# A change to a kernel

A Trainium2 kernel in Tile. Each change is traced through the code before it is run; then its result is given, and at the end why.

## The inputs

From the reference program:

~~~python
kernel_name = 'mk_seq_preln_d1_jaxref_r4_c6da50'
_drawn_inputs = setup_inputs
def setup_inputs(seed: int=0):
    np.random.seed(seed)
    _w = jnp.asarray
    def _L0_attn_setup():
        import jax, jax.numpy as jnp
        import numpy as np
        B, T, D = (4, 1024, 256)
        HD = 64
        H = D // HD
        C = 64
        key = jax.random.key(seed)
        k1, k2, k3 = jax.random.split(key, 3)
        out = jax.random.normal(k1, (B, T, D), jnp.float32)
        W_write = jax.random.normal(k2, (D, D), jnp.float32) * 0.03
        W_read = jax.random.normal(k3, (D, D), jnp.float32) * 0.03
        decay = jnp.full((H,), 4.6, jnp.float32)
        log_alpha = jnp.log(jnp.full((H,), 0.03, jnp.float32))
        return {'out': out, 'W_write': W_write, 'W_read': W_read, 'decay': decay, 'log_alpha': log_alpha}
    _L0_attn_in = _L0_attn_setup()
    def _L0_ffn_setup():
        import jax, jax.numpy as jnp
        import numpy as np
        NUM_EXPERTS = 8
        TOP_K = 2
        key = jax.random.key(seed)
        ks = jax.random.split(key, 6)
        B, S, D, F = (2, 512, 256, 1024)
        E = NUM_EXPERTS
        sd = 1.0 / np.sqrt(D)
        sf = 1.0 / np.sqrt(F)
        return {'x': jax.random.normal(ks[0], (B, S, D), dtype=jnp.float32), 'gate_w': jax.random.normal(ks[1], (E, D), dtype=jnp.float32) * sd, 'w1': jax.random.uniform(ks[2], (F, E, D), dtype=jnp.float32, minval=-sd, maxval=sd), 'b1': jax.random.uniform(ks[3], (E, F), dtype=jnp.float32, minval=-sd, maxval=sd), 'w2': jax.random.uniform(ks[4], (D, E, F), dtype=jnp.float32, minval=-sf, maxval=sf), 'b2': jax.random.uniform(ks[5], (E, D), dtype=jnp.float32, minval=-sf, maxval=sf)}
    _L0_ffn_in = _L0_ffn_setup()
    _d = {'L0_attn_out': _L0_attn_in['out'], 'L0_attn_W_write': _L0_attn_in['W_write'], 'L0_attn_W_read': _L0_attn_in['W_read'], 'L0_attn_decay': _L0_attn_in['decay'], 'L0_attn_log_alpha': _L0_attn_in['log_alpha'], 'L0_ffn_gate_w': _L0_ffn_in['gate_w'], 'L0_ffn_w1': _L0_ffn_in['w1'], 'L0_ffn_b1': _L0_ffn_in['b1'], 'L0_ffn_w2': _L0_ffn_in['w2'], 'L0_ffn_b2': _L0_ffn_in['b2']}
    _x0 = _d['L0_attn_out']
    _d['L0_attn_out'] = jax.random.normal(jax.random.fold_in(jax.random.key(seed), 1), (2, 2048, 256), dtype=_x0.dtype)
    del _x0
    return _d
def setup_inputs(seed=0):
    import zlib
    import numpy as np
    out = dict(_drawn_inputs(seed))
    spreads = {'L0_attn_decay': (4.599999904632568, 0.2), 'L0_attn_log_alpha': (-3.5065579414367676, 0.2)}
    factors = {'L0_ffn_b1': 8.0, 'L0_ffn_b2': 8.0}
    for name, (base, spread) in spreads.items():
        noise = np.random.default_rng([zlib.crc32(name.encode()), seed]).standard_normal(out[name].shape)
        drawn = base * np.exp(spread * noise) if base else spread * noise
        out[name] = jnp.asarray(drawn.astype(out[name].dtype))
    for name, factor in factors.items():
        out[name] = (out[name] * factor).astype(out[name].dtype)
    return out
~~~

## The kernel

This version passes the check below.

~~~python
from contextlib import ExitStack
import concourse.bass as bass
import concourse.tile as tile
from concourse import mybir
from concourse.ap import dram_disjoint_views
from concourse.bass import IndirectOffsetOnAxis, ds
from concourse.masks import make_identity
from concourse._compat import with_exitstack
F32 = mybir.dt.float32
I32 = mybir.dt.int32
AF = mybir.ActivationFunctionType
ALU = mybir.AluOpType
AX = mybir.AxisListType
PSUM = bass.MemoryType.PSUM
ENG = mybir.EngineType
P = 128
B, T, D = 2, 2048, 256
H, HD = 4, 64
E, F = 8, 1024
N = B * T
NC = T // P
G = 4
NG = N // (G * P)
FC = F // P
SB = 256
HB = SB // 2
RB = N + HB
ROW = D + E + 1
DUMMY = E * RB
EPS = 1e-5
def full_by(q):
    return max(0, -(-(2 * G * P * (q + 1) - E * (SB - 1)) // SB))
EARLY = [full_by(q) - (full_by(q - 1) if q else 0) for q in range(NG - 1)]
NEARLY = sum(EARLY)
NHALF = (2 * N + E * (HB - 1)) // HB - 2 * NEARLY
NDBL = (NHALF - E) // 2
NSGL = NHALF - 2 * NDBL
NMAX = NHALF // 2
NTILE = NEARLY + NDBL + NSGL
@with_exitstack
def block_kernel(
    ctx: ExitStack,
    tc: tile.TileContext,
    x: bass.AP,
    wwT: bass.AP,
    wrT: bass.AP,
    wr: bass.AP,
    decay: bass.AP,
    log_alpha: bass.AP,
    gateT: bass.AP,
    w1: bass.AP,
    b1: bass.AP,
    w2: bass.AP,
    b2: bass.AP,
    out: bass.AP,
    slots: bass.AP,
):
    nc = tc.nc
    keep = ctx.enter_context(tc.tile_pool(name="keep", bufs=1))
    grp = ctx.enter_context(tc.tile_pool(name="grp", bufs=2))
    chk = ctx.enter_context(tc.tile_pool(name="chk", bufs=2))
    sml = ctx.enter_context(tc.tile_pool(name="sml", bufs=2))
    tok = ctx.enter_context(tc.tile_pool(name="tok", bufs=3))
    ps_t = ctx.enter_context(tc.tile_pool(name="ps_t", bufs=1, space=PSUM))
    ps_m = ctx.enter_context(tc.tile_pool(name="ps_m", bufs=3, space=PSUM))
    ps_s = ctx.enter_context(tc.tile_pool(name="ps_s", bufs=1, space=PSUM))
    ps_y = ctx.enter_context(tc.tile_pool(name="ps_y", bufs=1, space=PSUM))
    def one(shape, dt, name):
        return keep.tile(shape, dt, name=name)
    w2_sb = one([P, E, FC * D], F32, "w2_sb")
    b1_sb = one([P, E, FC], F32, "b1_sb")
    def load_x(p):
        xin = chk.tile([P, B, D], F32, tag="xin", name=f"xin_{p}", bufs=3)
        nc.sync.dma_start(xin, x.rearrange("b t d -> t b d")[p * P : (p + 1) * P])
        return xin
    ctx.enter_context(tc.manual_schedule(engines={ENG.PE, ENG.DVE, ENG.Activation, ENG.Pool, ENG.SP}))
    wwg = one([P, 2, D + E], F32, "wwg")
    wrg = one([P, 2, D + E], F32, "wrg")
    dec = one([P, 6], F32, "dec")
    lal = one([P, 2], F32, "lal")
    wr_sb = chk.tile([P, 2, D], F32, tag="A", name="wr_sb")
    xins = {0: load_x(0)}
    nc.scalar.dma_start(dec, decay)
    nc.scalar.dma_start(lal, log_alpha)
    nc.sync.dma_start(wwg[:, :, :D], wwT.rearrange("(c p) o -> p c o", p=P))
    nc.scalar.dma_start(wwg[:, :, D:], gateT.rearrange("(c p) e -> p c e", p=P))
    xins[1] = load_x(1)
    nc.scalar.dma_start(wrg[:, :, :D], wrT.rearrange("(c p) o -> p c o", p=P))
    nc.scalar.dma_start(wr_sb, wr.rearrange("(c p) o -> p c o", p=P))
    def iota(t, pattern, base, step):
        nc.gpsimd.iota(t, pattern, base=base, channel_multiplier=step, allow_small_or_imprecise_dtypes=True)
        return t
    ident = one([P, P], F32, "ident")
    make_identity(nc, ident)
    expo = one([P, G], F32, "expo")
    nc.gpsimd.memset(expo, -0.5)
    age = iota(one([P, P], F32, "age"), [[1, P]], -1, -1)
    pos = iota(one([P, P], F32, "pos"), [[1, P]], 0, 0)
    left = iota(one([P, 1], F32, "left"), [[0, 1]], P - 1, -1)
    neg = one([P, 6], F32, "neg")
    nc.vector.tensor_scalar(neg, dec, -1.0, None, ALU.mult)
    mag = one([P, 6], F32, "mag")
    nc.vector.tensor_tensor(mag, dec, neg, ALU.max)
    lg = one([P, 6], F32, "lg")
    nc.scalar.activation(lg, mag, AF.Exp, scale=-1.0)
    alpha = one([P, 2], F32, "alpha")
    nc.scalar.activation(alpha, lal, AF.Exp)
    nc.vector.tensor_scalar(neg, neg, 0.0, None, ALU.max)
    nc.vector.tensor_scalar(age, age, 0.0, None, ALU.max)
    def decays():
        nc.vector.tensor_scalar(lg, lg, 1.0, None, ALU.add)
        nc.scalar.activation(lg, lg, AF.Ln)
        yield
        nc.vector.tensor_tensor(lg, lg, neg, ALU.add)
        nc.vector.tensor_scalar(lg, lg, -1.0, None, ALU.mult)
        nc.vector.tensor_scalar(g_w, lg[:, 0:H], left, None, ALU.mult)
        for h in range(H):
            nc.scalar.activation(dmask[:, h % 2, h // 2, :], age, AF.Exp, scale=lg[:, h : h + 1])
        dmask4 = dmask.rearrange("p j g c -> p (j g) c")
        nc.gpsimd.affine_select(
            out=dmask4, in_=dmask4, pattern=[[0, H], [1, P]], compare_op=ALU.is_gt,
            fill=0.0, base=0, channel_multiplier=-1,
        )
        nc.scalar.activation(g_w, g_w, AF.Exp)
        nc.scalar.activation(g_c, lg[:, 4:6], AF.Exp, scale=float(P))
        for hh in range(2):
            nc.scalar.activation(g_p[:, hh, :], pos, AF.Exp, scale=lg[:, 4 + hh : 5 + hh])
        yield
    dmask = one([P, 2, 2, P], F32, "dmask")
    g_p = one([P, 2, P], F32, "g_p")
    g_w = one([P, H], F32, "g_w")
    g_c = one([P, 2], F32, "g_c")
    ones = one([P, P], F32, "ones")
    before = one([P, P], F32, "before")
    state = [one([P, 2, P], F32, f"state_{b}") for b in range(B)]
    pcol = one([P, 1], F32, "pcol")
    ebase, e_of, rank_e = one([P, E], F32, "ebase"), one([P, E], F32, "e_of"), one([P, E], F32, "rank_e")
    carry, taken = one([P, E], F32, "carry"), one([P, E], F32, "taken")
    jj = one([P, NMAX], F32, "jj")
    token = one([P, NC, B], F32, "token")
    base_e = one([P, G, E], F32, "base_e")
    def setup_rest():
        nc.gpsimd.memset(ones, 1.0)
        for b in range(B):
            nc.gpsimd.memset(state[b], 0.0)
        iota(pcol, [[0, 1]], 0, 1)
        for half in range(SB // P):
            empty = one([P, ROW], F32, f"empty_{half}")
            nc.gpsimd.memset(empty, 0.0)
            nc.gpsimd.tensor_scalar(empty[:, ROW - 1 : ROW], pcol, float(N + half * P), None, ALU.add)
            nc.scalar.dma_start(slots[DUMMY + half * P : DUMMY + (half + 1) * P, :], empty)
            nc.scalar.dma_start(out[N + half * P : N + (half + 1) * P, :], empty[:, :D])
            empties.append(empty)
        nc.gpsimd.memset(before, 1.0)
        nc.gpsimd.affine_select(
            out=before, in_=before, pattern=[[1, P]], compare_op=ALU.is_gt,
            fill=0.0, base=0, channel_multiplier=-1,
        )
        iota(ebase, [[RB, E]], 0, 0)
        iota(e_of, [[1, E]], 0, 0)
        iota(rank_e, [[-1, E]], E, 0)
        nc.gpsimd.tensor_copy(carry, ebase)
        nc.gpsimd.tensor_copy(taken, ebase)
        iota(jj, [[1, NMAX]], 0, 0)
        iota(token, [[P, NC], [T, B]], 0, 1)
        nc.gpsimd.memset(base_e, 2.718281828459045)
        nc.scalar.dma_start(b1_sb, b1)
    empties = []
    slot_views = iter(dram_disjoint_views(slots, 2 * N // P + E + NTILE))
    out_views = iter(dram_disjoint_views(out, NC + 2 * NTILE))
    def behind(ins, names):
        for name in names:
            tc.add_manual_dep(
                ins.ins, name, mybir.DependencyInfo(mybir.DependencyClass.Sync, mybir.DependencyReason.DATA),
                reason="rows in DRAM",
            )
        names.clear()
    def wide(t, k):
        return t.unsqueeze(2).to_broadcast([P, t.shape[1], k])
    def by_e(t, n):
        return t.unsqueeze(1).to_broadcast([P, n, t.shape[1]])
    def rstd_of(var, n, name):
        ve = sml.tile([P, n], F32, tag=f"ve{n}", name=f"ve_{name}")
        nc.vector.tensor_scalar(ve, var, EPS, None, ALU.add)
        r = sml.tile([P, n], F32, tag=f"rstd{n}", name=f"rstd_{name}")
        nc.gpsimd.tensor_tensor(r, ve, expo[:, :n], ALU.pow)
        return ve, r
    def shift_of(mean, r, n, name):
        nm = sml.tile([P, n], F32, tag=f"shift{n}", name=f"shift_{name}")
        nc.vector.scalar_tensor_tensor(nm, mean, -1.0, r, ALU.mult, ALU.mult)
        return nm
    gsum = one([P, E], F32, "gsum")
    ys, wks, yTs, x1s, ups, stats2, rgs, wkgs = {}, {}, {}, {}, {}, {}, {}, {}
    landing = []
    def group_tiles(q):
        if q not in x1s:
            x1s[q] = grp.tile([P, G, D + E], F32, tag="x1", name=f"x1_{q}")
            stats2[q] = grp.tile([P, G, 2], F32, tag="mv2", name=f"mv2_{q}")
        return x1s[q], stats2[q]
    def norm_stats(p):
        xin = xins[p]
        st = sml.tile([P, B, 6], F32, tag="st", name=f"st_{p}")
        mv = sml.tile([P, B, 2], F32, tag="mv", name=f"mv_{p}", bufs=3)
        for b in range(B):
            nc.vector.bn_stats(st[:, b, :], xin[:, b, :])
            nc.vector.bn_aggr(mv[:, b, :], st[:, b, :])
        ups[p] = (mv, *rstd_of(mv[:, :, 1], B, f"a{p}"))
    def norm(p):
        q, at = p // 2, 2 * (p % 2)
        xin = xins.pop(p)
        mv, ve, rstd = ups[p]
        shift = shift_of(mv[:, :, 0], rstd, B, f"a{p}")
        y = chk.tile([P, B, D], F32, tag="y", name=f"y_{p}", bufs=3)
        for b in range(B):
            nc.vector.tensor_scalar(
                y[:, b, :], xin[:, b, :], rstd[:, b : b + 1], shift[:, b : b + 1], ALU.mult, ALU.add
            )
        wk = chk.tile([P, B, D], F32, tag="wk", name=f"wk_{p}")
        if p == 0:
            nc.gpsimd.memset(wk[0:1, :, :], 0.0)
        else:
            nc.sync.dma_start(wk[0:1, :, :], ys[p - 1][127:128, :, :])
        nc.sync.dma_start(wk[1:113, :, :], y[0:112, :, :])
        nc.sync.dma_start(wk[113:128, :, :], y[112:127, :, :])
        ys[p], wks[p] = y, wk
        if p + 2 < NC:
            xins[p + 2] = load_x(p + 2)
        up = sml.tile([P, B], F32, tag="up", name=f"up_{p}")
        nc.vector.tensor_scalar(up, rstd, 1.0, None, ALU.add)
        x1, _ = group_tiles(q)
        for b in range(B):
            nc.scalar.activation(
                x1[:, at + b, :D], xin[:, b, :], AF.Identity, bias=shift[:, b : b + 1], scale=up[:, b : b + 1]
            )
    def gate_parts(p):
        mv, ve, rstd = ups[p]
        std1 = sml.tile([P, B], F32, tag="std1", name=f"std1_{p}", bufs=3)
        nc.vector.tensor_tensor(std1, ve, rstd, ALU.mult)
        nc.vector.tensor_scalar(std1, std1, 1.0, None, ALU.add)
        mg = sml.tile([P, B, E], F32, tag="mg", name=f"mg_{p}", bufs=3)
        nc.vector.tensor_tensor(mg, wide(mv[:, :, 0], E), by_e(gsum, B), ALU.mult)
        ups[p] = (std1, mg)
    def transposes(p):
        yT = chk.tile([P, B, 2, P + 1], F32, tag="yT", name=f"yT_{p}")
        pt = ps_t.tile([P, B, 2, P], F32, tag="pt", name=f"pt_{p}")
        for b in range(B):
            for c in range(2):
                nc.tensor.transpose(pt[:, b, c, :], ys[p][:, b, c * P : (c + 1) * P], ident)
        if p == 0:
            nc.gpsimd.memset(yT[:, :, :, 0:1], 0.0)
            nc.vector.tensor_copy(yT[:, :, :, 1:], pt)
        else:
            nc.scalar.copy(yT[:, :, :, 0:1], yTs[p - 1][:, :, :, P : P + 1])
            nc.scalar.copy(yT[:, :, :, 1:], pt)
        yTs[p] = yT
    def scaled(p):
        easy = nc.gpsimd if p < 4 else nc.vector
        if p < NC - 1:
            wkg = chk.tile([P, B, H, HD], F32, tag="wkg", name=f"wkg_{p}", bufs=1)
            for b in range(B):
                easy.tensor_tensor(
                    wkg[:, b], wks[p][:, b, :].rearrange("p (h d) -> p h d", h=H),
                    g_w.unsqueeze(2).to_broadcast([P, H, HD]), ALU.mult,
                )
            wkgs[p] = wkg.rearrange("p b h d -> p b (h d)")
        if p:
            rg = chk.tile([P, B, 2, P], F32, tag="rg", name=f"rg_{p}", bufs=1)
            for b in range(B):
                easy.tensor_tensor(rg[:, b], yTs[p][:, b, :, 1:], g_p, ALU.mult)
            rgs[p] = rg
    def attention(p):
        q, at = p // 2, 2 * (p % 2)
        first, last = p == 0, p == NC - 1
        x1, mv2 = group_tiles(q)
        yT = yTs[p]
        vs, As, rdTs = {}, {}, {}
        for b in range(B):
            keys, now = yT[:, b, :, 0:P], yT[:, b, :, 1:]
            pv = ps_m.tile([P, D + E], F32, tag="pm", name=f"pv_{p}_{b}")
            for c in range(2):
                nc.tensor.matmul(pv, lhsT=now[:, c, :], rhs=wwg[:, c, :], start=(c == 0), stop=(c == 1))
            pS = ps_s.tile([P, 2, 512], F32, tag="pS", name=f"pS_{p}_{b}")
            for hh in range(2):
                for j in range(2):
                    r = slice(j * HD, (j + 1) * HD)
                    nc.tensor.matmul(
                        pS[:, j, hh * P : (hh + 1) * P], lhsT=keys[r, hh, :], rhs=now[r, hh, :],
                        start=True, stop=True,
                    )
            v = chk.tile([P, D + E], F32, tag="v", name=f"v_{p}_{b}")
            nc.scalar.copy(v, pv)
            A = chk.tile([P, 2, 2, P], F32, tag="A", name=f"A_{p}_{b}")
            nc.vector.tensor_tensor(
                A.rearrange("p j g c -> p j (g c)"), pS[:, :, : 2 * P],
                dmask.rearrange("p j g c -> p j (g c)"), ALU.mult,
            )
            vs[b], As[b] = v, A
            if b == 1 and not last:
                norm_stats(p + 1)
            yield
        for b in range(B):
            v, A = vs[b], As[b]
            pR = ps_m.tile([P, 2, P], F32, tag="pm", name=f"pR_{p}_{b}")
            for hh in range(2):
                if not first:
                    nc.tensor.matmul(
                        pR[:, hh, :], lhsT=state[b][:, hh, :], rhs=rgs[p][:, b, hh, :], start=True, stop=False,
                    )
                for j in range(2):
                    hs = slice((2 * hh + j) * HD, (2 * hh + j + 1) * HD)
                    nc.tensor.matmul(
                        pR[j * HD : (j + 1) * HD, hh, :], lhsT=v[:, hs], rhs=A[:, j, hh, :],
                        start=first, stop=True,
                    )
            rdT = chk.tile([P, 2, P], F32, tag="rdT", name=f"rdT_{p}_{b}")
            nc.scalar.copy(rdT, pR)
            rdTs[b] = rdT
            if b == 0 and not last:
                norm(p + 1)
            if not last:
                pW = ps_m.tile([P, 2, P], F32, tag="pm", name=f"pW_{p}_{b}")
                for hh in range(2):
                    nc.tensor.matmul(
                        pW[:, hh, :], lhsT=wkgs[p][:, b, hh * P : (hh + 1) * P], rhs=v[:, hh * P : (hh + 1) * P],
                        start=True, stop=True,
                    )
                for hh in range(2):
                    for j in range(2):
                        r = slice(j * HD, (j + 1) * HD)
                        nc.vector.scalar_tensor_tensor(
                            state[b][r, hh, r], state[b][r, hh, r], g_c[r, hh : hh + 1], pW[r, hh, r],
                            ALU.mult, ALU.add,
                        )
            yield
        if not last:
            transposes(p + 1)
        gate_parts(p)
        std1, mg = ups.pop(p)
        for b in range(B):
            nc.vector.scalar_tensor_tensor(
                x1[:, at + b, D:], vs[b][:, D:], std1[:, b : b + 1], mg[:, b, :], ALU.mult, ALU.add
            )
        yield
        st2 = sml.tile([P, B, 6], F32, tag="st2", name=f"st2_{p}")
        for b in range(B):
            pO = ps_m.tile([P, D + E], F32, tag="pm", name=f"pO_{p}_{b}")
            for c in range(2):
                nc.tensor.matmul(pO, lhsT=rdTs[b][:, c, :], rhs=wrg[:, c, :], start=(c == 0), stop=(c == 1))
            nc.vector.tensor_tensor(x1[:, at + b, :], x1[:, at + b, :], pO, ALU.add)
            nc.vector.bn_stats(st2[:, b, :], x1[:, at + b, :D])
            nc.vector.bn_aggr(mv2[:, at + b, :], st2[:, b, :])
            if b == B - 1:
                rows = next(out_views)[:N].rearrange("(b t) d -> t b d", b=B)
                landing.append(nc.sync.dma_start(rows[p * P : (p + 1) * P], x1[:, at : at + B, :D]).ins.name)
                if not last:
                    scaled(p + 1)
            yield
    filled = []
    def to_slots(index, rows):
        filled.append(
            nc.gpsimd.indirect_dma_start(
                out=next(slot_views), out_offset=IndirectOffsetOnAxis(ap=index, axis=0), in_=rows, in_offset=None,
            ).ins.name
        )
    def route(q):
        x1, mv2 = x1s[q], stats2[q]
        _, rstd2 = rstd_of(mv2[:, :, 1], G, f"b{q}")
        yield
        pay = grp.tile([P, G, ROW], F32, tag="pay", name=f"pay_{q}", bufs=1)
        def mat(name):
            return sml.tile([P, G, E], F32, tag=name, name=f"{name}_{q}")
        def col(name):
            return sml.tile([P, G], F32, tag=name, name=f"{name}_{q}")
        pL, pr, mx = mat("pL"), mat("pr"), col("mx")
        nc.vector.tensor_tensor(pL, wide(mv2[:, :, 0], E), by_e(gsum, G), ALU.mult)
        nc.vector.tensor_tensor(pL, x1[:, :, D:], pL, ALU.subtract)
        nc.vector.tensor_tensor(pL, pL, wide(rstd2, E), ALU.mult)
        nc.vector.tensor_reduce(mx, pL, AX.X, ALU.max)
        nc.vector.tensor_tensor(pr, pL, wide(mx, E), ALU.subtract)
        nc.gpsimd.tensor_tensor(pr, base_e, pr, ALU.pow)
        shift2 = shift_of(mv2[:, :, 0], rstd2, G, f"b{q}")
        yield
        eq, oh0, oh1, ohs, sm = mat("eq"), mat("oh0"), mat("oh1"), mat("ohs"), col("sm")
        def pick(src, oh):
            nc.vector.tensor_tensor(eq, src, wide(mx, E), ALU.is_equal)
            nc.vector.tensor_tensor(eq, eq, by_e(rank_e, G), ALU.mult)
            nc.vector.tensor_reduce(sm, eq, AX.X, ALU.max)
            nc.vector.tensor_tensor(oh, by_e(rank_e, G), wide(sm, E), ALU.is_equal)
        def payload(i):
            nc.scalar.activation(
                pay[:, i, 0:D], x1[:, i, :D], AF.Identity, bias=shift2[:, i : i + 1], scale=rstd2[:, i : i + 1]
            )
        payload(0)
        pick(pL, oh0)
        yield
        payload(1)
        nc.vector.scalar_tensor_tensor(ohs, oh0, -1e30, pL, ALU.mult, ALU.add)
        nc.vector.tensor_reduce(mx, ohs, AX.X, ALU.max)
        pick(ohs, oh1)
        nc.vector.tensor_tensor(ohs, oh0, oh1, ALU.add)
        yield
        payload(2)
        pK = ps_m.tile([P, 2, G * E], F32, tag="pm", name=f"pK_{q}")
        nc.tensor.matmul(pK[:, 0, :], lhsT=before, rhs=ohs.rearrange("p g e -> p (g e)"), start=True, stop=True)
        nc.tensor.matmul(pK[:, 1, :], lhsT=ones, rhs=ohs.rearrange("p g e -> p (g e)"), start=True, stop=True)
        cnt = sml.tile([P, 2, G * E], F32, tag="cnt", name=f"cnt_{q}")
        nc.vector.tensor_copy(cnt, pK)
        yield
        payload(3)
        for i in range(G):
            es = slice(i * E, (i + 1) * E)
            nc.vector.tensor_tensor(cnt[:, 0, es], cnt[:, 0, es], carry, ALU.add)
            nc.vector.tensor_tensor(carry, carry, cnt[:, 1, es], ALU.add)
            if i == 1:
                yield
        yield
        nc.vector.tensor_reduce(sm, pr, AX.X, ALU.add)
        nc.vector.reciprocal(sm, sm)
        nc.vector.tensor_tensor(pr, pr, wide(sm, E), ALU.mult)
        nc.vector.tensor_tensor(pay[:, :, D : D + E], pr, ohs, ALU.mult)
        nc.vector.tensor_copy(
            pay[:, :, ROW - 1 : ROW], token[:, 2 * q : 2 * q + 2, :].rearrange("p c b -> p (c b)").unsqueeze(2)
        )
        yield
        at = cnt[:, 0, :].rearrange("p (g e) -> p g e", e=E)
        slot_i = sml.tile([P, 2, G], I32, tag="slot_i", name=f"slot_i_{q}")
        for k, oh in enumerate((oh0, oh1)):
            nc.vector.tensor_tensor(oh, oh, at, ALU.mult)
            slot = sml.tile([P, G], F32, tag=f"slot{k}", name=f"slot_{q}_{k}")
            nc.vector.tensor_reduce(slot, oh, AX.X, ALU.add)
            nc.vector.tensor_copy(slot_i[:, k, :], slot)
            yield
            for i in range(G):
                to_slots(slot_i[:, k, i : i + 1], pay[:, i, :])
                if i % 2:
                    yield
        yield from dispatch(q) if q < NG - 1 else dispatch_rest()
    tiles = []
    def whole(n_f, n, name):
        upto = sml.tile([P, E], F32, tag="upto", name=f"upto_{name}")
        nc.vector.tensor_copy(upto[:, 0:1], n_f[:, 0:1])
        for e in range(1, E):
            nc.vector.tensor_tensor(upto[:, e : e + 1], upto[:, e - 1 : e], n_f[:, e : e + 1], ALU.add)
        yield
        origin = sml.tile([P, E], F32, tag="origin", name=f"origin_{name}")
        nc.vector.tensor_tensor(origin, upto, n_f, ALU.subtract)
        nc.vector.scalar_tensor_tensor(origin, origin, -float(SB), taken, ALU.mult, ALU.add)
        tmp = sml.tile([P, n, E], F32, tag=f"tmp{n}", name=f"tmp_{name}", bufs=1)
        pick = sml.tile([P, n, E], F32, tag=f"pick{n}", name=f"pick_{name}", bufs=1)
        nc.vector.tensor_tensor(tmp, wide(jj[:, :n], E), by_e(upto, n), ALU.is_ge)
        ef = sml.tile([P, n], F32, tag=f"ef{n}", name=f"ef_{name}", bufs=1)
        nc.vector.tensor_reduce(ef, tmp, AX.X, ALU.add)
        nc.vector.tensor_tensor(pick, wide(ef, E), by_e(e_of, n), ALU.is_equal)
        yield
        nc.vector.tensor_tensor(tmp, pick, by_e(origin, n), ALU.mult)
        row = sml.tile([P, n], F32, tag=f"row{n}", name=f"row_{name}", bufs=1)
        nc.vector.tensor_reduce(row, tmp, AX.X, ALU.add)
        nc.vector.scalar_tensor_tensor(row, jj[:, :n], float(SB), row, ALU.mult, ALU.add)
        return ef, row, pick
    def dispatch(q):
        n = EARLY[q]
        if not n:
            return
        n_i = sml.tile([P, E], I32, tag="n_i", name=f"n_i_{q}")
        n_f = sml.tile([P, E], F32, tag="n_f", name=f"n_f_{q}")
        nc.vector.tensor_tensor(n_i, carry, taken, ALU.subtract)
        nc.vector.tensor_scalar(n_i, n_i, SB.bit_length() - 1, None, ALU.logical_shift_right)
        nc.vector.tensor_copy(n_f, n_i)
        yield
        ef, row, pick = yield from whole(n_f, n, str(q))
        t_e = one([P, n], I32, f"t_e_{q}")
        t_row = one([P, n], I32, f"t_row_{q}")
        hot = one([P, n, E], F32, f"hot_{q}")
        nc.vector.tensor_copy(t_row, row)
        nc.vector.tensor_copy(t_e, ef)
        yield
        nc.vector.tensor_copy(hot, pick)
        got = sml.tile([P, E], F32, tag="got", name=f"got_{q}")
        nc.vector.tensor_reduce(got, pick.rearrange("p n e -> p e n"), AX.X, ALU.add)
        nc.vector.scalar_tensor_tensor(taken, got, float(SB), taken, ALU.mult, ALU.add)
        tiles.extend((t_e[0:1, j : j + 1], t_row[0:1, j : j + 1], hot[:, j, :], 2) for j in range(n))
    def dispatch_rest():
        gap_i = one([P, E], I32, "gap_i")
        nc.vector.tensor_scalar(gap_i, carry, pcol, None, ALU.add)
        n_i, odd_i = one([P, E], I32, "n_i"), one([P, E], I32, "odd_i")
        n_f, odd = one([P, E], F32, "n_f"), one([P, E], F32, "odd")
        nc.vector.tensor_tensor(n_i, carry, taken, ALU.subtract)
        nc.vector.tensor_scalar(n_i, n_i, HB - 1, None, ALU.add)
        nc.vector.tensor_scalar(n_i, n_i, HB.bit_length() - 1, None, ALU.logical_shift_right)
        for e in range(E):
            to_slots(gap_i[:, e : e + 1], empties[0])
        yield
        nc.vector.tensor_scalar(odd_i, n_i, 1, None, ALU.bitwise_and)
        nc.vector.tensor_scalar(n_i, n_i, 1, None, ALU.logical_shift_right)
        nc.vector.tensor_copy(odd, odd_i)
        nc.vector.tensor_copy(n_f, n_i)
        yield
        ef, row, _ = yield from whole(n_f, NMAX, "rest")
        act = one([P, NMAX], F32, "act")
        nc.vector.tensor_scalar(act, ef, float(E), None, ALU.is_lt)
        yield
        NX = 2 * (NMAX - NDBL)
        NL = E + NX
        l_e, l_row, l_act = one([P, NL], F32, "l_e"), one([P, NL], F32, "l_row"), one([P, NL], F32, "l_act")
        nc.vector.tensor_copy(l_e[:, :E], e_of)
        nc.vector.scalar_tensor_tensor(l_row[:, :E], n_f, float(SB), taken, ALU.mult, ALU.add)
        nc.vector.tensor_copy(l_act[:, :E], odd)
        for half in range(2):
            to = slice(E + half, NL, 2)
            nc.vector.tensor_copy(l_e[:, to], ef[:, NDBL:])
            nc.vector.tensor_scalar(l_row[:, to], row[:, NDBL:], float(half * HB), None, ALU.add)
            nc.vector.tensor_copy(l_act[:, to], act[:, NDBL:])
        yield
        rank = one([P, NL], F32, "rank")
        nc.vector.tensor_copy(rank[:, 0:1], l_act[:, 0:1])
        for k in range(1, NL):
            nc.vector.tensor_tensor(rank[:, k : k + 1], rank[:, k - 1 : k], l_act[:, k : k + 1], ALU.add)
            if k % 6 == 0:
                yield
        nc.vector.tensor_tensor(rank, rank, l_act, ALU.mult)
        yield
        tmp_s, pick_s = one([P, NSGL, NL], F32, "tmp_s"), one([P, NSGL, NL], F32, "pick_s")
        j1 = one([P, NSGL], F32, "j1")
        nc.vector.tensor_scalar(j1, jj[:, :NSGL], 1.0, None, ALU.add)
        nc.vector.tensor_tensor(pick_s, wide(j1, NL), by_e(rank, NSGL), ALU.is_equal)
        NT = NDBL + NSGL
        t_e, t_row, t_act = one([P, NT], F32, "t_e"), one([P, NT], F32, "t_row"), one([P, NT], F32, "t_act")
        nc.vector.tensor_copy(t_act[:, :NDBL], act[:, :NDBL])
        nc.vector.tensor_copy(t_row[:, :NDBL], row[:, :NDBL])
        nc.vector.tensor_scalar(t_e[:, :NDBL], ef[:, :NDBL], float(E - 1), None, ALU.min)
        nc.vector.tensor_reduce(t_act[:, NDBL:], pick_s, AX.X, ALU.add)
        yield
        nc.vector.tensor_tensor(tmp_s, pick_s, by_e(l_row, NSGL), ALU.mult)
        nc.vector.tensor_reduce(t_row[:, NDBL:], tmp_s, AX.X, ALU.add)
        nc.vector.tensor_tensor(tmp_s, pick_s, by_e(l_e, NSGL), ALU.mult)
        nc.vector.tensor_reduce(t_e[:, NDBL:], tmp_s, AX.X, ALU.add)
        yield
        nc.vector.scalar_tensor_tensor(t_row, t_row, -float(DUMMY), t_act, ALU.add, ALU.mult)
        tile_e, tile_row = one([P, NT], I32, "tile_e"), one([P, NT], I32, "tile_row")
        nc.vector.tensor_scalar(tile_row, t_row, float(DUMMY), None, ALU.add)
        nc.vector.tensor_copy(tile_e, t_e)
        hot = one([P, NT, E], F32, "hot")
        nc.vector.tensor_tensor(hot, wide(t_e, E), by_e(e_of, NT), ALU.is_equal)
        tiles.extend(
            (tile_e[0:1, j : j + 1], tile_row[0:1, j : j + 1], hot[:, j, :], 2 if j < NDBL else 1)
            for j in range(NT)
        )
    got, ready = {}, {}
    stream = {"asked": 0, "piece": 0}
    due = []
    added = []
    def load(src, engine, most):
        _, (value,) = nc.values_load_multi_w_load_instructions(
            src, [engine], min_val=0, max_val=most, bass_reorder=False
        )
        return value
    def ask(t):
        e_at, row_at, _, nh = tiles[t]
        r0, ev = load(row_at, ENG.SP, DUMMY), load(e_at, ENG.SP, E - 1)
        xg = tok.tile([P, nh, ROW], F32, tag="xg", name=f"xg_{t}")
        behind(
            nc.sync.dma_start(xg, next(slot_views)[ds(r0, nh * P), :].rearrange("(s p) r -> p s r", p=P)), filled
        )
        b2c = tok.tile([P, D], F32, tag="b2c", name=f"b2c_{t}")
        nc.sync.dma_start(b2c, b2[ds(ev, 1), :].to_broadcast([P, D]))
        w1c = tok.tile([P, 2, F], F32, tag="w1c", name=f"w1c_{t}")
        nc.sync.dma_start(
            w1c.rearrange("p c f -> p (c f)"), w1.rearrange("e p n -> (e p) n")[ds(ev * P, P), :]
        )
        got[t] = (xg, b2c, w1c)
    def ask_on(upto):
        while stream["asked"] < min(upto, len(tiles)):
            ask(stream["asked"])
            stream["asked"] += 1
    def prepare(t):
        e_at, _, hot, nh = tiles[t]
        xg, b2c, w1c = got.pop(t)
        px = ps_t.tile([P, 2, nh * P], F32, tag="pt", name=f"px_{t}")
        for c in range(2):
            for s in range(nh):
                nc.tensor.transpose(px[:, c, s * P : (s + 1) * P], xg[:, s, c * P : (c + 1) * P], ident)
        xT = tok.tile([P, 2, nh * P], F32, tag="xT", name=f"xT_{t}", bufs=2)
        nc.vector.tensor_copy(xT, px)
        yield
        ev = load(e_at, ENG.DVE, E - 1)
        b1c = tok.tile([P, FC], F32, tag="b1c", name=f"b1c_{t}")
        nc.vector.tensor_copy(b1c.unsqueeze(1), b1_sb[:, ds(ev, 1), :])
        w2c = tok.tile([P, FC, D], F32, tag="w2c", name=f"w2c_{t}", bufs=2)
        nc.vector.tensor_copy(
            w2c.rearrange("p c d -> p (c d)").unsqueeze(1), w2_sb[:, ds(ev, 1), :]
        )
        yield
        cw = tok.tile([P, nh, E], F32, tag="cw", name=f"cw_{t}", bufs=2)
        nc.vector.tensor_tensor(cw, xg[:, :, D : D + E], by_e(hot, nh), ALU.mult)
        wt = tok.tile([P, nh], F32, tag="wt", name=f"wt_{t}")
        nc.vector.tensor_reduce(wt, cw, AX.X, ALU.add)
        dest = tok.tile([P, nh], I32, tag="dest", name=f"dest_{t}", bufs=6)
        nc.vector.tensor_copy(dest.unsqueeze(2), xg[:, :, ROW - 1 : ROW])
        ready[t] = dict(nh=nh, xT=xT, b1c=b1c, w1c=w1c, w2c=w2c, wt=wt, dest=dest, b2c=b2c)
    coming = []
    def second(t, fc, hT):
        r = ready[t]
        nh = r["nh"]
        if fc == 0:
            r["py"] = ps_y.tile([P, 2, 2 * D], F32, tag="py", name=f"py_{t}")
        for s in range(nh):
            nc.tensor.matmul(
                r["py"][:, s, :D], lhsT=hT[:, s * P : (s + 1) * P], rhs=r["w2c"][:, fc, :],
                start=(fc == 0), stop=(fc == FC - 1),
            )
        if fc == FC - 1:
            yo = tok.tile([P, nh, D], F32, tag="yo", name=f"yo_{t}")
            nc.vector.tensor_tensor(
                yo, r["py"][:, :nh, :D], r["b2c"].unsqueeze(1).to_broadcast([P, nh, D]), ALU.add
            )
            earlier = landing + added
            landing.clear()
            added.clear()
            for s in range(nh):
                nc.vector.tensor_scalar(yo[:, s, :], yo[:, s, :], r["wt"][:, s : s + 1], None, ALU.mult)
                add = nc.gpsimd.indirect_dma_start(
                    out=next(out_views), out_offset=IndirectOffsetOnAxis(ap=r["dest"][:, s : s + 1], axis=0),
                    in_=yo[:, s, :], in_offset=None, compute_op=ALU.add,
                )
                behind(add, earlier)
                added.append(add.ins.name)
            del ready[t]
    def piece():
        t, fc = divmod(stream["piece"], FC)
        if t >= len(tiles):
            return False
        if t not in ready:
            ask_on(t + 1)
            if not coming:
                coming.append(prepare(t))
            for _ in coming.pop():
                pass
        if fc == 1:
            ask_on(t + 3)
        if fc >= 4 and t + 1 < len(tiles) and t + 1 not in ready:
            ask_on(t + 2)
            if not coming:
                coming.append(prepare(t + 1))
            if next(coming[0], True):
                coming.pop()
        r = ready[t]
        ph = ps_m.tile([P, r["nh"] * P], F32, tag="pm", name=f"ph_{t}_{fc}")
        for c in range(2):
            nc.tensor.matmul(
                ph, lhsT=r["w1c"][:, c, fc * P : (fc + 1) * P], rhs=r["xT"][:, c, :],
                start=(c == 0), stop=(c == 1),
            )
        hT = tok.tile([P, r["nh"] * P], F32, tag="hT", name=f"hT_{t}_{fc}", bufs=5)
        nc.scalar.activation(hT, ph, AF.Gelu_apprx_tanh, bias=r["b1c"][:, fc : fc + 1])
        due.append((t, fc, hT))
        while len(due) > (3 if fc == 2 else 2):
            second(*due.pop(0))
        stream["piece"] += 1
        return True
    start = decays()
    norm_stats(0)
    next(start)
    norm(0)
    transposes(0)
    next(start)
    setup_rest()
    for c in range(2):
        nc.vector.tensor_scalar(wrg[:, c, :D], wrg[:, c, :D], alpha[:, c : c + 1], None, ALU.mult)
    scaled(0)
    def gate_products():
        pg = ps_m.tile([P, 3, E], F32, tag="pm", name="pg")
        for m in range(2):
            for c in range(2):
                nc.tensor.matmul(
                    pg[:, m, :], lhsT=wr_sb[:, c, m * P : (m + 1) * P], rhs=wwg[:, c, D:], start=(c == 0), stop=(c == 1)
                )
        for c in range(2):
            nc.tensor.matmul(pg[:, 2, :], lhsT=ones, rhs=wwg[:, c, D:], start=(c == 0), stop=(c == 1))
        for m in range(2):
            nc.vector.tensor_scalar(wrg[:, m, D:], pg[:, m, :], alpha[:, m : m + 1], None, ALU.mult)
        nc.vector.tensor_copy(gsum, pg[:, 2, :])
    gate_products()
    STEPS = 7
    routing = []
    def advance(n):
        for _ in range(n):
            if routing and next(routing[0], routing) is routing:
                routing.pop()
    def pieces_by(p, k):
        g = (p - 3) * STEPS + k - 3
        spans = [EARLY[0]] + list(EARLY[1:])
        total, n = 0, 0.0
        for e in spans:
            share = min(max(g + 1, 0), 2 * STEPS) / (2 * STEPS)
            n += e * FC * share
            g -= 2 * STEPS
        return int(n)
    for p in range(NC):
        if p < E // 2:
            for e in range(2 * p, 2 * p + 2):
                nc.scalar.dma_start(w2_sb[:, e, :], w2[e])
        if p % 2 == 0 and p:
            routing.append(route(p // 2 - 1))
        for k, _ in enumerate(attention(p)):
            todo = pieces_by(p, k) - stream["piece"]
            if todo <= 0:
                advance(4)
            for _ in range(todo):
                piece()
                advance(2)
        if p % 2 == 0:
            advance(99)
        ask_on(stream["piece"] // FC + 2)
    routing.append(route(NG - 1))
    while piece():
        advance(2)
    advance(99)
    while piece():
        pass
    while due:
        second(*due.pop(0))
def kernel(
    L0_attn_out, L0_attn_W_write, L0_attn_W_read, L0_attn_decay, L0_attn_log_alpha,
    L0_ffn_gate_w, L0_ffn_w1, L0_ffn_b1, L0_ffn_w2, L0_ffn_b2,
):
    import numpy as np
    import concourse.bacc as bacc
    from concourse.bass_utils import run_bass_kernel_spmd
    def by_pair(a):
        return np.repeat(np.asarray(a).reshape(2, 2).T, HD, axis=0)
    decay = np.asarray(L0_attn_decay)
    w1 = np.asarray(L0_ffn_w1).transpose(1, 2, 0).reshape(E, 2, P, F).transpose(0, 2, 1, 3)
    w2 = np.asarray(L0_ffn_w2).transpose(1, 2, 0).reshape(E, FC, P, D).transpose(0, 2, 1, 3)
    ins = {
        "x": L0_attn_out,
        "wwT": np.asarray(L0_attn_W_write).T,
        "wrT": np.asarray(L0_attn_W_read).T,
        "wr": L0_attn_W_read,
        "decay": np.concatenate([np.broadcast_to(decay, (P, H)), by_pair(decay)], axis=1),
        "log_alpha": by_pair(L0_attn_log_alpha),
        "gateT": np.asarray(L0_ffn_gate_w).T,
        "w1": w1.reshape(E, P, 2 * F),
        "b1": np.asarray(L0_ffn_b1).reshape(E, FC, P).transpose(2, 0, 1),
        "w2": w2.reshape(E, P, FC * D),
        "b2": L0_ffn_b2,
    }
    nc = bacc.Bacc("TRN2", target_bir_lowering=False, num_devices=1)
    arrays, args = {}, []
    for name, a in ins.items():
        a = np.ascontiguousarray(a)
        arrays[f"in_{name}"] = a
        args.append(nc.dram_tensor(f"in_{name}", a.shape, mybir.dt.from_np(a.dtype), kind="ExternalInput").ap())
    out = nc.dram_tensor("out_0", (N + SB, D), F32, kind="ExternalOutput").ap()
    slots = nc.dram_tensor("slots", (DUMMY + SB, ROW), F32, kind="Internal").ap()
    with tile.TileContext(nc) as tc:
        block_kernel(tc, *args, out, slots)
    r = run_bass_kernel_spmd(nc, [arrays], core_ids=[0])
    return r.results[0]["out_0"][:N].reshape(B, T, D)
~~~

## The check

Each version is built for the chip and then run in the instruction-level simulator with its race detector on. The run must end, and the outputs must be finite and agree with the reference within bounds. A version can fail by a data race, a semaphore race, a deadlock, NaN or inf, wrong values, a read of memory that it has not written, or a refusal by the build. The simulator fills memory that was never written with NaN and refuses most reads of bytes that still belong to an earlier tile. Tile gives a tile its slot at its first write; tiles of one tag take their slots in the order in which the code first writes them, while other ready work may be reordered; a deadlock over slots is found when the kernel is built. The race detector takes semaphore waits and drains, with what follows from them, as order. Queue order serves between TensorE's matmuls and transposes, except in the row-tile case below; on another engine it does not order a compute instruction's write after an earlier compute instruction's read, whatever the distance. It also counts as data races, when nothing orders them, two engines on one PSUM bank and 32-partition quadrant, reads included; two matmuls from different row tiles of one tiling mode into one bank and quadrant; and two Pool instructions in which different Q7 cores both read or both write the same 16 partitions, the cores being counted from each operand's start partition. A wait on an engine's compute instruction covers its earlier compute instructions. Most reads of SBUF or PSUM bytes last written under another tensor's name are refused, padding included.

## Change 1, to the kernel above

~~~diff
--- before.py
+++ after.py
@@ -191,6 +191,9 @@
         return nm
     gsum = one([P, E], F32, "gsum")
     ys, wks, yTs, x1s, ups, stats2, rgs, wkgs = {}, {}, {}, {}, {}, {}, {}, {}
+    shifts, decayed = {}, {}
+    EASY = 6
+    mark = {}
     landing = []
     def group_tiles(q):
         if q not in x1s:
@@ -206,15 +209,19 @@
             nc.vector.bn_aggr(mv[:, b, :], st[:, b, :])
         ups[p] = (mv, *rstd_of(mv[:, :, 1], B, f"a{p}"))
     def norm(p):
-        q, at = p // 2, 2 * (p % 2)
-        xin = xins.pop(p)
+        xin = xins[p]
         mv, ve, rstd = ups[p]
         shift = shift_of(mv[:, :, 0], rstd, B, f"a{p}")
         y = chk.tile([P, B, D], F32, tag="y", name=f"y_{p}", bufs=3)
         for b in range(B):
-            nc.vector.tensor_scalar(
-                y[:, b, :], xin[:, b, :], rstd[:, b : b + 1], shift[:, b : b + 1], ALU.mult, ALU.add
-            )
+            if 0 < p < EASY:
+                nc.scalar.activation(
+                    y[:, b, :], xin[:, b, :], AF.Identity, bias=shift[:, b : b + 1], scale=rstd[:, b : b + 1]
+                )
+            else:
+                nc.vector.tensor_scalar(
+                    y[:, b, :], xin[:, b, :], rstd[:, b : b + 1], shift[:, b : b + 1], ALU.mult, ALU.add
+                )
         wk = chk.tile([P, B, D], F32, tag="wk", name=f"wk_{p}")
         if p == 0:
             nc.gpsimd.memset(wk[0:1, :, :], 0.0)
@@ -227,6 +234,10 @@
             xins[p + 2] = load_x(p + 2)
         up = sml.tile([P, B], F32, tag="up", name=f"up_{p}")
         nc.vector.tensor_scalar(up, rstd, 1.0, None, ALU.add)
+        shifts[p] = (shift, up)
+    def sums(p):
+        q, at = p // 2, 2 * (p % 2)
+        xin, (shift, up) = xins.pop(p), shifts.pop(p)
         x1, _ = group_tiles(q)
         for b in range(B):
             nc.scalar.activation(
@@ -254,7 +265,7 @@
             nc.scalar.copy(yT[:, :, :, 1:], pt)
         yTs[p] = yT
     def scaled(p):
-        easy = nc.gpsimd if p < 4 else nc.vector
+        easy = nc.gpsimd if p < EASY else nc.vector
         if p < NC - 1:
             wkg = chk.tile([P, B, H, HD], F32, tag="wkg", name=f"wkg_{p}", bufs=1)
             for b in range(B):
@@ -266,12 +277,25 @@
         if p:
             rg = chk.tile([P, B, 2, P], F32, tag="rg", name=f"rg_{p}", bufs=1)
             for b in range(B):
-                easy.tensor_tensor(rg[:, b], yTs[p][:, b, :, 1:], g_p, ALU.mult)
+                nc.vector.tensor_tensor(rg[:, b], yTs[p][:, b, :, 1:], g_p, ALU.mult)
             rgs[p] = rg
+    def second_stats(p):
+        q, at = p // 2, 2 * (p % 2)
+        x1, mv2 = group_tiles(q)
+        st2 = sml.tile([P, B, 6], F32, tag="st2", name=f"st2_{p}")
+        for b in range(B):
+            nc.vector.bn_stats(st2[:, b, :], x1[:, at + b, :D])
+            nc.vector.bn_aggr(mv2[:, at + b, :], st2[:, b, :])
+    def decay_state():
+        for b in range(B):
+            decayed[b] = chk.tile([P, 2, P], F32, tag=f"decayed_{b}", name="decayed", bufs=1)
+            nc.gpsimd.tensor_tensor(
+                decayed[b], state[b], g_c.unsqueeze(2).to_broadcast([P, 2, P]), ALU.mult
+            )
     def attention(p):
         q, at = p // 2, 2 * (p % 2)
         first, last = p == 0, p == NC - 1
-        x1, mv2 = group_tiles(q)
+        x1, _ = group_tiles(q)
         yT = yTs[p]
         vs, As, rdTs = {}, {}, {}
         for b in range(B):
@@ -288,15 +312,19 @@
                         start=True, stop=True,
                     )
             v = chk.tile([P, D + E], F32, tag="v", name=f"v_{p}_{b}")
-            nc.scalar.copy(v, pv)
+            mark[0] = nc.scalar.copy(v, pv).ins.name
             A = chk.tile([P, 2, 2, P], F32, tag="A", name=f"A_{p}_{b}")
             nc.vector.tensor_tensor(
                 A.rearrange("p j g c -> p j (g c)"), pS[:, :, : 2 * P],
                 dmask.rearrange("p j g c -> p j (g c)"), ALU.mult,
             )
             vs[b], As[b] = v, A
-            if b == 1 and not last:
-                norm_stats(p + 1)
+            if b == 1:
+                if not first:
+                    second_stats(p - 1)
+                if not last:
+                    norm_stats(p + 1)
+                    decay_state()
             yield
         for b in range(B):
             v, A = vs[b], As[b]
@@ -313,7 +341,7 @@
                         start=first, stop=True,
                     )
             rdT = chk.tile([P, 2, P], F32, tag="rdT", name=f"rdT_{p}_{b}")
-            nc.scalar.copy(rdT, pR)
+            mark[0] = nc.scalar.copy(rdT, pR).ins.name
             rdTs[b] = rdT
             if b == 0 and not last:
                 norm(p + 1)
@@ -324,16 +352,14 @@
                         pW[:, hh, :], lhsT=wkgs[p][:, b, hh * P : (hh + 1) * P], rhs=v[:, hh * P : (hh + 1) * P],
                         start=True, stop=True,
                     )
-                for hh in range(2):
-                    for j in range(2):
-                        r = slice(j * HD, (j + 1) * HD)
-                        nc.vector.scalar_tensor_tensor(
-                            state[b][r, hh, r], state[b][r, hh, r], g_c[r, hh : hh + 1], pW[r, hh, r],
-                            ALU.mult, ALU.add,
-                        )
+                for j in range(2):
+                    r = slice(j * HD, (j + 1) * HD)
+                    nc.vector.tensor_tensor(state[b][r, :, r], decayed[b][r, :, r], pW[r, :, r], ALU.add)
             yield
         if not last:
             transposes(p + 1)
+            sums(p + 1)
+            scaled(p + 1)
         gate_parts(p)
         std1, mg = ups.pop(p)
         for b in range(B):
@@ -341,28 +367,26 @@
                 x1[:, at + b, D:], vs[b][:, D:], std1[:, b : b + 1], mg[:, b, :], ALU.mult, ALU.add
             )
         yield
-        st2 = sml.tile([P, B, 6], F32, tag="st2", name=f"st2_{p}")
         for b in range(B):
             pO = ps_m.tile([P, D + E], F32, tag="pm", name=f"pO_{p}_{b}")
             for c in range(2):
                 nc.tensor.matmul(pO, lhsT=rdTs[b][:, c, :], rhs=wrg[:, c, :], start=(c == 0), stop=(c == 1))
             nc.vector.tensor_tensor(x1[:, at + b, :], x1[:, at + b, :], pO, ALU.add)
-            nc.vector.bn_stats(st2[:, b, :], x1[:, at + b, :D])
-            nc.vector.bn_aggr(mv2[:, at + b, :], st2[:, b, :])
             if b == B - 1:
                 rows = next(out_views)[:N].rearrange("(b t) d -> t b d", b=B)
                 landing.append(nc.sync.dma_start(rows[p * P : (p + 1) * P], x1[:, at : at + B, :D]).ins.name)
-                if not last:
-                    scaled(p + 1)
             yield
+        if last:
+            second_stats(p)
     filled = []
     def to_slots(index, rows):
-        filled.append(
-            nc.gpsimd.indirect_dma_start(
-                out=next(slot_views), out_offset=IndirectOffsetOnAxis(ap=index, axis=0), in_=rows, in_offset=None,
-            ).ins.name
-        )
+        put = nc.gpsimd.indirect_dma_start(
+            out=next(slot_views), out_offset=IndirectOffsetOnAxis(ap=index, axis=0), in_=rows, in_offset=None,
+        )
+        behind(put, [mark[0]])
+        filled.append(put.ins.name)
     def route(q):
+        easy = nc.gpsimd if 2 * q + 3 < EASY else nc.vector
         x1, mv2 = x1s[q], stats2[q]
         _, rstd2 = rstd_of(mv2[:, :, 1], G, f"b{q}")
         yield
@@ -372,13 +396,16 @@
         def col(name):
             return sml.tile([P, G], F32, tag=name, name=f"{name}_{q}")
         pL, pr, mx = mat("pL"), mat("pr"), col("mx")
-        nc.vector.tensor_tensor(pL, wide(mv2[:, :, 0], E), by_e(gsum, G), ALU.mult)
-        nc.vector.tensor_tensor(pL, x1[:, :, D:], pL, ALU.subtract)
-        nc.vector.tensor_tensor(pL, pL, wide(rstd2, E), ALU.mult)
+        easy.tensor_tensor(pL, wide(mv2[:, :, 0], E), by_e(gsum, G), ALU.mult)
+        easy.tensor_tensor(pL, x1[:, :, D:], pL, ALU.subtract)
+        easy.tensor_tensor(pL, pL, wide(rstd2, E), ALU.mult)
         nc.vector.tensor_reduce(mx, pL, AX.X, ALU.max)
-        nc.vector.tensor_tensor(pr, pL, wide(mx, E), ALU.subtract)
-        nc.gpsimd.tensor_tensor(pr, base_e, pr, ALU.pow)
+        easy.tensor_tensor(pr, pL, wide(mx, E), ALU.subtract)
         shift2 = shift_of(mv2[:, :, 0], rstd2, G, f"b{q}")
+        if easy is nc.gpsimd:
+            nc.scalar.activation(pr, pr, AF.Exp)
+        else:
+            nc.gpsimd.tensor_tensor(pr[:, : G // 2], base_e[:, : G // 2], pr[:, : G // 2], ALU.pow)
         yield
         eq, oh0, oh1, ohs, sm = mat("eq"), mat("oh0"), mat("oh1"), mat("ohs"), col("sm")
         def pick(src, oh):
@@ -400,17 +427,24 @@
         nc.vector.tensor_tensor(ohs, oh0, oh1, ALU.add)
         yield
         payload(2)
+        yield
+        payload(3)
+        nc.vector.tensor_copy(
+            pay[:, :, ROW - 1 : ROW], token[:, 2 * q : 2 * q + 2, :].rearrange("p c b -> p (c b)").unsqueeze(2)
+        )
+        if easy is nc.vector:
+            nc.gpsimd.tensor_tensor(pr[:, G // 2 :], base_e[:, G // 2 :], pr[:, G // 2 :], ALU.pow)
+        yield
         pK = ps_m.tile([P, 2, G * E], F32, tag="pm", name=f"pK_{q}")
         nc.tensor.matmul(pK[:, 0, :], lhsT=before, rhs=ohs.rearrange("p g e -> p (g e)"), start=True, stop=True)
         nc.tensor.matmul(pK[:, 1, :], lhsT=ones, rhs=ohs.rearrange("p g e -> p (g e)"), start=True, stop=True)
         cnt = sml.tile([P, 2, G * E], F32, tag="cnt", name=f"cnt_{q}")
         nc.vector.tensor_copy(cnt, pK)
         yield
-        payload(3)
         for i in range(G):
             es = slice(i * E, (i + 1) * E)
-            nc.vector.tensor_tensor(cnt[:, 0, es], cnt[:, 0, es], carry, ALU.add)
-            nc.vector.tensor_tensor(carry, carry, cnt[:, 1, es], ALU.add)
+            easy.tensor_tensor(cnt[:, 0, es], cnt[:, 0, es], carry, ALU.add)
+            easy.tensor_tensor(carry, carry, cnt[:, 1, es], ALU.add)
             if i == 1:
                 yield
         yield
@@ -418,9 +452,6 @@
         nc.vector.reciprocal(sm, sm)
         nc.vector.tensor_tensor(pr, pr, wide(sm, E), ALU.mult)
         nc.vector.tensor_tensor(pay[:, :, D : D + E], pr, ohs, ALU.mult)
-        nc.vector.tensor_copy(
-            pay[:, :, ROW - 1 : ROW], token[:, 2 * q : 2 * q + 2, :].rearrange("p c b -> p (c b)").unsqueeze(2)
-        )
         yield
         at = cnt[:, 0, :].rearrange("p (g e) -> p g e", e=E)
         slot_i = sml.tile([P, 2, G], I32, tag="slot_i", name=f"slot_i_{q}")
@@ -430,11 +461,14 @@
             nc.vector.tensor_reduce(slot, oh, AX.X, ALU.add)
             nc.vector.tensor_copy(slot_i[:, k, :], slot)
             yield
+        numbers = dispatch(q) if q < NG - 1 else dispatch_rest()
+        for k in range(2):
             for i in range(G):
                 to_slots(slot_i[:, k, i : i + 1], pay[:, i, :])
-                if i % 2:
+                yield
+                if next(numbers, numbers) is not numbers:
                     yield
-        yield from dispatch(q) if q < NG - 1 else dispatch_rest()
+        yield from numbers
     tiles = []
     def whole(n_f, n, name):
         upto = sml.tile([P, E], F32, tag="upto", name=f"upto_{name}")
@@ -481,14 +515,15 @@
         tiles.extend((t_e[0:1, j : j + 1], t_row[0:1, j : j + 1], hot[:, j, :], 2) for j in range(n))
     def dispatch_rest():
         gap_i = one([P, E], I32, "gap_i")
-        nc.vector.tensor_scalar(gap_i, carry, pcol, None, ALU.add)
+        nc.vector.tensor_copy(gap_i, carry)
         n_i, odd_i = one([P, E], I32, "n_i"), one([P, E], I32, "odd_i")
         n_f, odd = one([P, E], F32, "n_f"), one([P, E], F32, "odd")
         nc.vector.tensor_tensor(n_i, carry, taken, ALU.subtract)
         nc.vector.tensor_scalar(n_i, n_i, HB - 1, None, ALU.add)
         nc.vector.tensor_scalar(n_i, n_i, HB.bit_length() - 1, None, ALU.logical_shift_right)
         for e in range(E):
-            to_slots(gap_i[:, e : e + 1], empties[0])
+            at = load(gap_i[0:1, e : e + 1], ENG.SP, DUMMY - P)
+            filled.append(nc.sync.dma_start(next(slot_views)[ds(at, P), :], empties[0]).ins.name)
         yield
         nc.vector.tensor_scalar(odd_i, n_i, 1, None, ALU.bitwise_and)
         nc.vector.tensor_scalar(n_i, n_i, 1, None, ALU.logical_shift_right)
@@ -651,7 +686,7 @@
                 start=(c == 0), stop=(c == 1),
             )
         hT = tok.tile([P, r["nh"] * P], F32, tag="hT", name=f"hT_{t}_{fc}", bufs=5)
-        nc.scalar.activation(hT, ph, AF.Gelu_apprx_tanh, bias=r["b1c"][:, fc : fc + 1])
+        mark[0] = nc.scalar.activation(hT, ph, AF.Gelu_apprx_tanh, bias=r["b1c"][:, fc : fc + 1]).ins.name
         due.append((t, fc, hT))
         while len(due) > (3 if fc == 2 else 2):
             second(*due.pop(0))
@@ -663,6 +698,7 @@
     norm(0)
     transposes(0)
     next(start)
+    sums(0)
     setup_rest()
     for c in range(2):
         nc.vector.tensor_scalar(wrg[:, c, :D], wrg[:, c, :D], alpha[:, c : c + 1], None, ALU.mult)
@@ -679,7 +715,6 @@
         for m in range(2):
             nc.vector.tensor_scalar(wrg[:, m, D:], pg[:, m, :], alpha[:, m : m + 1], None, ALU.mult)
         nc.vector.tensor_copy(gsum, pg[:, 2, :])
-    gate_products()
     STEPS = 7
     routing = []
     def advance(n):
@@ -699,11 +734,13 @@
         if p < E // 2:
             for e in range(2 * p, 2 * p + 2):
                 nc.scalar.dma_start(w2_sb[:, e, :], w2[e])
-        if p % 2 == 0 and p:
-            routing.append(route(p // 2 - 1))
         for k, _ in enumerate(attention(p)):
+            if p == 0 and k == 1:
+                gate_products()
+            if p % 2 == 0 and p and k == 1:
+                routing.append(route(p // 2 - 1))
             todo = pieces_by(p, k) - stream["piece"]
-            if todo <= 0:
+            if todo <= 0 or p < EASY:
                 advance(4)
             for _ in range(todo):
                 piece()
~~~

### Trace

1. Hunks in order.
- New dicts `shifts`, `decayed`, `mark`, and `EASY = 6`.
- `norm` writes `y` on ScalarE for 0<p<6. The `x1` write moves to `sums(p)`, and `xins.pop` with it.
- `scaled`: `wkg` goes to Pool for p<6, `rg` always to VectorE.
- `second_stats` (tags `st2`, `mv2`) and `decay_state` (tags `decayed_0/1`, bufs=1) are new.
- `attention`: the state update uses `decayed`; stats run one chunk late; `sums` and `scaled` follow `transposes`.
- `to_slots` gains a dependency on `mark[0]`.
- `route`: `easy` engine, exponentials split, `pK` later, scatters interleaved with `dispatch`.
- `dispatch_rest`: gap rows are written by eight SP DMAs at register offsets.
- `gate_products` moves to p=0, k=1; `route` is appended at k=1.

2. `xin` has three buffers and is now read longer. `norm(p)` loads `xin_{p+2}` into the slot of `xin_{p-1}`. The last reader of that one is `sums(p-1)`, emitted in attention(p-2), while `norm(p)` runs in attention(p-1). At the start, `norm(0)` loads `xin_2` into the third free slot, and `sums(0)` pops `xin_0` later. `shift` and `up` (bufs=2) are read by `sums` before the next `norm`. Closed.

3. `x1` has two slots. `x1_{q+1}` is first written by `sums(2q+2)` in attention(2q+1), k=4. It needs `x1_{q-1}`, whose `route(q-1)` ended with `advance(99)` at p=2q. `second_stats(p-1)` is emitted in attention(p) before the yield k=1, and `route(p // 2 - 1)` is appended at k=1, so `mv2` is full before `rstd_of(mv2[:, :, 1], ...)`. For the last chunk, `if last: second_stats(p)` runs as the generator is exhausted, before `route(NG - 1)`.

4. `decayed[b]` is written at k=1 from `state[b]` and `g_c`, and read at k=2 and k=3 by `tensor_tensor(state[b][r, :, r], decayed[b][r, :, r], pW[r, :, r], ALU.add)`. At p=0 the state is the memset zero. It is one PSUM and one SBUF input, and j=1 starts every operand at partition 64. The old update was state*g_c + pW over the same blocks, so the values agree. The repeated name `"decayed"` resembles the loop tiles that share a variable name, and each b has its own tag. `pR` reads `state[b]` before the update, which the tracked dependencies order. Pool operands start at partition 0, so cores own the same partitions.

5. `wkg` and `rg` have one buffer. `scaled(p+1)` comes at k=4, after the `pR` and `pW` matmuls of k=2 and k=3 that read chunk p. `yT_{p+1}` is emitted by `transposes(p + 1)` just before. `wk_{p+1}` is loaded in `norm(p+1)` at k=2. Closed.

6. Does moving `gate_products` deadlock on tag `A`? `wr_sb` holds one of two slots and `A_0_0` takes the other. `A_0_1` (emitted at k=1) must wait for the last reader of `wr_sb`, which is now emitted after it. PE order is pv_0_0, pS_0_0, pv_0_1, pS_0_1, then the pg matmuls. pS_0_1 needs only `A_0_0`'s read of the single pS buffer. `pg` takes the third `pm` slot; `ones` comes from Pool and `wwg`, `wr_sb` from DMA. None needs VectorE work behind `A_0_1`, so PE frees `wr_sb` and VectorE goes on. There is a backward wait but no cycle. `gsum` is next read by `gate_parts(0)` at k=4, and `wrg[:, :, D:]` at k=5, both after their writes.

7. Can a tile be asked for before all its rows are scattered? `dispatch(q)` has four yields, and it is advanced once after each `to_slots`. Steps 1 to 12 of `route` precede the scatters. With EARLY nonzero, scatters and numbers alternate from step 13. After scatter 5 (step 21), step 22 ends `dispatch`, extends `tiles`, and issues scatter 6. Scatters 7 and 8 are still missing, so an `ask` in that window would miss them in `filled`.

8. EARLY is [0,1,4,4,4,4,4]. For `route(2)` at p=6 the targets for k=0..6 are 2,3,4,4,5,5,6. Advances: k=1 gives 2, k=2 gives 4, k=3 gives 8, k=4 gives 10 after piece 4, k=5 gives 14. Pieces 4 (8 steps done) and 5 (14 done) see `len(tiles)` = 1, so `t + 1 < len(tiles)` is false. `advance(99)` precedes the closing `ask_on`.

9. For later routes, at even p, the local targets are 11,13,16,18,20,22,25. Piece 17 (local tile 2, fc=1) calls `ask_on(t + 3)`, which would reach the next group's first tile. Steps done by then: 4 at k=1, 6 at k=2, 2 after piece 16, total 12. No tile is added yet. `tiles` grows at step 22, reached at the end of k=5. Piece 22 calls `ask_on(t + 2)`, which reaches local tile 3 only, already owned by the earlier group. Piece 24 has fc=0 and its tile is ready. The next ask follows `advance(99)`. Narrow, but closed.

10. The last route: `dispatch_rest` yields after the gap writes, after `odd`, twice in `whole`, after `act`, after the lists, then at k=6 and k=12 of rank (NL=16), and three more times. That is 11 yields, so all eight scatters precede `tiles.extend`. `route(0)` has an empty `dispatch`; `next(numbers, numbers)` simply returns the default.

11. Gap rows: `gap_i[0:1, e]` equals carry, all 512 tokens of the group included. The DMA writes [carry, carry+128) of expert e. The scatters of `route(7)` fall below carry, and early loads read below `taken`, so nothing overlaps. The largest start is 7*4224+4096 = 33664 = `DUMMY - P`. Content matches the old scatter of `empties[0]`. Each DMA name enters `filled`, and the next `ask` waits through `behind`. `slot_views` still gives 64+8+NTILE. `load` is defined before the generator runs.

12. `mark[0]` is set by `nc.scalar.copy(v, pv)` in chunk 0, well before the first scatter, and always names an earlier ScalarE instruction. It adds no backward edge.

13. Route arithmetic: for q=0,1 `pr` uses Exp; for others, two Pool pow halves cover indices 0..1 and 2..3 before `tensor_reduce(sm, pr, ...)`. Pool touches no PSUM: `cnt` is copied out by VectorE first. `carry` stays an exact integer below 2^24. `pay`'s token column is written before the first scatter. ScalarE's `y` takes per-partition bias and scale, the same affine.

14. Space: growth is 2 KiB. Estimated per partition: keep 84.6 kB, grp 12.8, chk 34.9, tok 66.3, sml about 5. That is about 203.6 kB against about 208 KiB. PSUM is unchanged at 1+3+2+2 = 8 banks.

15. Weighing: no fault was followed to a failure. The riskiest accesses are the `xg` load during the interleaved scatters, closed by the 12-step count before `ask_on(t + 3)` and by `advance(99)`, and the late `wr_sb` release, closed by PE order being free of `A_0_1`. What doubt remains lies in how the builder treats that backward slot wait. The forecast is a pass.

Verdict before the run: it passes the check (chance of passing: 82 in 100).

### Result

The version passed the check.

## Why change 1 passed

A near version read memory that it had not written, or went out of bounds:

~~~text
RuntimeError: Attempt to read data for sbuf tensor mv2_0_188 (id: 53) accessed memory that's partially uninitialized
~~~

From that version to this one:

~~~diff
--- before.py
+++ after.py
@@ -735,9 +735,9 @@
             for e in range(2 * p, 2 * p + 2):
                 nc.scalar.dma_start(w2_sb[:, e, :], w2[e])
-        if p % 2 == 0 and p:
-            routing.append(route(p // 2 - 1))
         for k, _ in enumerate(attention(p)):
             if p == 0 and k == 1:
                 gate_products()
+            if p % 2 == 0 and p and k == 1:
+                routing.append(route(p // 2 - 1))
             todo = pieces_by(p, k) - stream["piece"]
             if todo <= 0 or p < EASY:
~~~

Most exposed is the first read of `mv2`. This change moves the statistics of chunk p-1 out of `attention(p-1)` into `second_stats(p - 1)`. That call is emitted in `attention(p)` in the `if b == 1:` block, just before the yield seen as k=1. The guard `if p % 2 == 0 and p and k == 1: routing.append(route(p // 2 - 1))` starts the router only after that yield, so `rstd_of(mv2[:, :, 1], G, f"b{q}")` is emitted after all four columns of the group are written.

The near version appended `route(p // 2 - 1)` before the loop over `attention(p)`. At p=2, k=0 it calls `advance(4)`, whose first step reads `mv2_0`. Columns 0 and 1 were written by `second_stats(0)` in `attention(1)`. Columns 2 and 3 await `second_stats(1)`, which is emitted only on the way to k=1. This fits "mv2_0_188 ... partially uninitialized".

The rule comes from the check's text and the message: a read of a tile's bytes whose first write is emitted later finds unwritten memory or bytes that still belong to an earlier tile. The kernel before change 1 could append early, because `bn_aggr` for chunk p-1 was emitted inside `attention(p-1)`.

On a chip. No chip run of this version is shown, and a pass in the simulator leaves that open.

The trace in hindsight. The forecast was right. Step 3 decided it: it places `second_stats(p-1)` before the k=1 yield and the append at k=1, the very order the near version lacked. Step 15 then ranked the `xg` loads and `wr_sb` as riskiest and left out this read; that is a ranking, not a false fact.

Recounted and holding: 12 steps before the scatters, `tiles` extended at step 22, EARLY [0,1,4,4,4,4,4], 11 yields in `dispatch_rest`, NL=16, largest gap start 33664, growth 2 KiB.

The result settles the doubt left in step 15: the build accepted `A_0_1` waiting for a reader of `wr_sb` emitted after it.

To carry over. When a change defers a tile's writes into a later generator step, find the first step at which every reader can be advanced and check that all the writes, for every column read, are emitted before it.
